# A change to a kernel

A Trainium2 kernel in Tile for eight cores. Each change is traced through the code before it is run; then its result is given, and at the end why.

## The reference

~~~python
import numpy as np
import jax
import jax.numpy as jnp
def _softmax(x, axis=-1):
    return jax.nn.softmax(x, axis=axis)
def _gelu(x):
    return jax.nn.gelu(x, approximate=True)
def _silu(x):
    return jax.nn.silu(x)
def _sigmoid(x):
    return jax.nn.sigmoid(x)
def _layernorm(x, axis=-1, eps=1e-05):
    m = jnp.mean(x, axis=axis, keepdims=True)
    v = jnp.var(x, axis=axis, keepdims=True)
    return (x - m) / jnp.sqrt(v + eps)
def _scatter_add(tgt, idx, src, axis=0):
    return tgt.at[idx].add(src)
def _segment_sum(src, seg, n):
    return jax.ops.segment_sum(src, seg, n)
kernel_name = 'mk_macaron_d1_jaxref_r8_d07b52'
def setup_float32(seed: int=0):
    np.random.seed(seed)
    _w = jnp.asarray
    def _L0_attn_setup():
        import jax, jax.numpy as jnp
        import numpy as np
        import math
        DIM = 128
        NUM_HEADS = 16
        BATCH = 2
        SEQ = 256
        def _get_attention_slopes(n):
            def pow2_slopes(n):
                start = 2 ** (-2 ** (-(math.log2(n) - 3)))
                return [start * start ** i for i in range(n)]
            if math.log2(n).is_integer():
                return pow2_slopes(n)
            c = 2 ** math.floor(math.log2(n))
            return pow2_slopes(c) + _get_attention_slopes(2 * c)[0::2][:n - c]
        key = jax.random.key(0)
        k1, k2, k3 = jax.random.split(key, 3)
        x = jax.random.normal(k1, (BATCH, SEQ, DIM), dtype=jnp.float32)
        w_qkv = jax.random.normal(k2, (DIM, 3 * DIM), dtype=jnp.float32) / np.sqrt(DIM)
        w_proj = jax.random.normal(k3, (DIM, DIM), dtype=jnp.float32) / np.sqrt(DIM)
        return {'x': x, 'w_qkv': w_qkv, 'w_proj': w_proj}
    _L0_attn_in = _L0_attn_setup()
    def _L0_ffn_setup():
        import jax, jax.numpy as jnp
        import numpy as np
        D_MODEL = 128
        HIDDEN = 256
        E_ROUTED = 14
        E_SHARED = 2
        TOP_K = 2
        EPS = 1e-09
        RMS_EPS = 1.1920929e-07
        def _ffn(xn, rw, W1, W2):
            ms = jnp.mean(xn * xn, axis=-1, keepdims=True)
            h = xn * jax.lax.rsqrt(ms + RMS_EPS) * rw
            return jax.nn.silu(h @ W1) @ W2
        key = jax.random.key(0)
        ks = jax.random.split(key, 9)
        B, T = (2, 128)
        x = jax.random.normal(ks[0], (B, T, D_MODEL), dtype=jnp.float32)
        router_w = jax.random.normal(ks[1], (D_MODEL, E_ROUTED), dtype=jnp.float32) * 0.006
        rms_w = jnp.ones((E_ROUTED, D_MODEL), dtype=jnp.float32)
        w1 = jax.random.normal(ks[2], (E_ROUTED, D_MODEL, HIDDEN), dtype=jnp.float32) * 0.02
        w2 = jax.random.normal(ks[3], (E_ROUTED, HIDDEN, D_MODEL), dtype=jnp.float32) * 0.02
        rms_w_s = jnp.ones((E_SHARED, D_MODEL), dtype=jnp.float32)
        w1_s = jax.random.normal(ks[4], (E_SHARED, D_MODEL, HIDDEN), dtype=jnp.float32) * 0.02
        w2_s = jax.random.normal(ks[5], (E_SHARED, HIDDEN, D_MODEL), dtype=jnp.float32) * 0.02
        return {'x': x, 'router_w': router_w, 'rms_w': rms_w, 'w1': w1, 'w2': w2, 'rms_w_s': rms_w_s, 'w1_s': w1_s, 'w2_s': w2_s}
    _L0_ffn_in = _L0_ffn_setup()
    _d = {'L0_attn_x': _L0_attn_in['x'], 'L0_attn_w_qkv': _L0_attn_in['w_qkv'], 'L0_attn_w_proj': _L0_attn_in['w_proj'], 'L0_ffn_router_w': _L0_ffn_in['router_w'], 'L0_ffn_rms_w': _L0_ffn_in['rms_w'], 'L0_ffn_w1': _L0_ffn_in['w1'], 'L0_ffn_w2': _L0_ffn_in['w2'], 'L0_ffn_rms_w_s': _L0_ffn_in['rms_w_s'], 'L0_ffn_w1_s': _L0_ffn_in['w1_s'], 'L0_ffn_w2_s': _L0_ffn_in['w2_s']}
    _x0 = _d['L0_attn_x']
    _d['L0_attn_x'] = jax.random.normal(jax.random.fold_in(jax.random.key(0), 1), (4, 1024, 128), dtype=_x0.dtype)
    del _x0
    return _d
def reference_float32(L0_attn_x, L0_attn_w_qkv, L0_attn_w_proj, L0_ffn_router_w, L0_ffn_rms_w, L0_ffn_w1, L0_ffn_w2, L0_ffn_rms_w_s, L0_ffn_w1_s, L0_ffn_w2_s):
    def _L0_attn_ref(x, w_qkv, w_proj):
        import jax, jax.numpy as jnp
        import numpy as np
        import math
        DIM = 128
        NUM_HEADS = 16
        BATCH = 2
        SEQ = 256
        def _get_attention_slopes(n):
            def pow2_slopes(n):
                start = 2 ** (-2 ** (-(math.log2(n) - 3)))
                return [start * start ** i for i in range(n)]
            if math.log2(n).is_integer():
                return pow2_slopes(n)
            c = 2 ** math.floor(math.log2(n))
            return pow2_slopes(c) + _get_attention_slopes(2 * c)[0::2][:n - c]
        B, N, D = x.shape
        H = NUM_HEADS
        Dh = D // H
        qkv = x @ w_qkv
        q, k, v = jnp.split(qkv, 3, axis=-1)
        split_heads = lambda t: t.reshape(B, N, H, Dh).transpose(0, 2, 1, 3)
        q, k, v = (split_heads(q), split_heads(k), split_heads(v))
        scale = Dh ** (-0.5)
        att = jnp.einsum('bhnd,bhmd->bhnm', q, k) * scale
        slopes = jnp.asarray(_get_attention_slopes(H), dtype=att.dtype)
        pos_bias = slopes[None, :, None, None] * jnp.arange(N, dtype=att.dtype)[None, None, None, :]
        att = att + pos_bias
        big_neg = jnp.finfo(att.dtype).min
        causal = jnp.tril(jnp.ones((N, N), dtype=bool))[None, None]
        att = jnp.where(causal, att, big_neg)
        att = jax.nn.softmax(att, axis=-1)
        out = jnp.einsum('bhnm,bhmd->bhnd', att, v)
        out = out.transpose(0, 2, 1, 3).reshape(B, N, D)
        return out @ w_proj
    def _L0_ffn_ref(x, router_w, rms_w, w1, w2, rms_w_s, w1_s, w2_s):
        import jax, jax.numpy as jnp
        import numpy as np
        D_MODEL = 128
        HIDDEN = 256
        E_ROUTED = 14
        E_SHARED = 2
        TOP_K = 2
        EPS = 1e-09
        RMS_EPS = 1.1920929e-07
        def _ffn(xn, rw, W1, W2):
            ms = jnp.mean(xn * xn, axis=-1, keepdims=True)
            h = xn * jax.lax.rsqrt(ms + RMS_EPS) * rw
            return jax.nn.silu(h @ W1) @ W2
        B, T, D = x.shape
        N = B * T
        xf = x.reshape(N, D)
        gates = jax.nn.softmax(xf @ router_w, axis=-1)
        top_v, top_i = jax.lax.top_k(gates, TOP_K)
        masked = jnp.zeros_like(gates).at[jnp.arange(N)[:, None], top_i].set(top_v)
        masked = masked / (masked.sum(axis=-1, keepdims=True) + EPS)
        routed = jax.vmap(lambda rw_, W1_, W2_: _ffn(xf, rw_, W1_, W2_))(rms_w, w1, w2)
        routed_out = jnp.einsum('end,ne->nd', routed, masked)
        shared = jax.vmap(lambda rw_, W1_, W2_: _ffn(xf, rw_, W1_, W2_))(rms_w_s, w1_s, w2_s).sum(0)
        return (routed_out + shared).reshape(B, T, D)
    x = L0_attn_x
    x = x + 0.5 * _L0_ffn_ref(_layernorm(x, axis=-1), L0_ffn_router_w, L0_ffn_rms_w, L0_ffn_w1, L0_ffn_w2, L0_ffn_rms_w_s, L0_ffn_w1_s, L0_ffn_w2_s)
    x = x + _L0_attn_ref(_layernorm(x, axis=-1), L0_attn_w_qkv, L0_attn_w_proj)
    x = x + 0.5 * _L0_ffn_ref(_layernorm(x, axis=-1), L0_ffn_router_w, L0_ffn_rms_w, L0_ffn_w1, L0_ffn_w2, L0_ffn_rms_w_s, L0_ffn_w1_s, L0_ffn_w2_s)
    return x
_drawn_inputs = setup_float32
def setup_float32(seed=0):
    import zlib
    import numpy as np
    out = dict(_drawn_inputs(seed))
    spreads = {'L0_ffn_rms_w': (1.0, 0.6), 'L0_ffn_rms_w_s': (1.0, 0.6)}
    factors = {}
    for name, (base, spread) in spreads.items():
        noise = np.random.default_rng([zlib.crc32(name.encode()), seed]).standard_normal(out[name].shape)
        drawn = base * np.exp(spread * noise) if base else spread * noise
        out[name] = jnp.asarray(drawn.astype(out[name].dtype))
    for name, factor in factors.items():
        out[name] = (out[name] * factor).astype(out[name].dtype)
    return out
def setup_inputs():
    return {k: jnp.asarray(v).astype(jnp.bfloat16) for k, v in setup_float32(0).items()}
def reference(**inputs):
    out = reference_float32(**{k: v.astype(jnp.float32) for k, v in inputs.items()})
    return jax.tree.map(lambda v: v.astype(jnp.bfloat16), out)
~~~

## The kernel

This version passes the check below. Parts that the changes do not touch are left out, as marked.

~~~python
import math
import ml_dtypes
import numpy as np
import concourse.bass as bass
from concourse import mybir
from concourse.libnrt import PhysicalAddress, get_dma_mask_from_physical, logical_to_physical_core_id
F32 = mybir.dt.float32
BF16 = mybir.dt.bfloat16
U32 = mybir.dt.uint32
ACT = mybir.ActivationFunctionType
ALU = mybir.AluOpType
AX = mybir.AxisListType
EPS = 1e-5
RMS_EPS = 1.1920929e-07
GATE_EPS = 1e-9
NODE = 128
CHIP = 8
H, DH = 16, 8
FAR = -1024.0
EXP_RANGE = 82.0
SHIFT = -3.0
SCALE = DH ** -0.5
def input_shard_spec():
    return {"L0_attn_x": (("core_a", "core_b"), None, None)}
def _bf(a):
    return np.asarray(a, np.float32).astype(ml_dtypes.bfloat16)
def _split3(v):
    v = np.asarray(v, np.float64)
    hi = _bf(v).astype(np.float64)
    mid = _bf(v - hi).astype(np.float64)
    lo = _bf(v - hi - mid).astype(np.float64)
    return hi, mid, lo
# ... lines 33 to 80 left out
def kernel(tc, ins, outs):
# ... lines 82 to 106 left out
    ):
        class Bank:
            def __init__(self, tag, offset, bufs):
                self.kw = dict(tag=tag, offset=offset, bufs=bufs)
            def tile(self, shape, dtype, name):
                return ps.tile(shape, dtype, name=name, **self.kw)
# ... lines 113 to 116 left out
        pacc = Bank("acc", 12288, 1)
        pm = Bank("m", 14336, 1)
        xall = bp.tile([128, 4, 2, 128], BF16, name="xall")
        nc.sync.dma_start(xall[:], x_in[0].rearrange("(t p two) d -> p t two d", two=2, p=128))
        rms_b = cp.tile([16, 128], BF16, name="rms_b")
        nc.scalar.dma_start(rms_b[0:2, :], ins["L0_ffn_rms_w_s"][:])
        w1 = bp.tile([128, 16, 256], BF16, name="w1")
        w2 = bp.tile([128, 16, 2, 128], BF16, name="w2")
        nc.sync.dma_start(w1[:, 0:2], ins["L0_ffn_w1_s"][:].rearrange("e d f -> d e f"))
        nc.scalar.dma_start(rms_b[2:16, :], ins["L0_ffn_rms_w"][:])
        idb = cp.tile([128, 128], BF16, name="idb")
        nc.scalar.dma_start(idb[:], idb_d[:])
        nc.sync.dma_start(w1[:, 2:6], ins["L0_ffn_w1"][0:4].rearrange("e d f -> d e f"))
        idf = cp.tile([128, 128], F32, name="idf")
        nc.scalar.dma_start(idf[:], idf_d[:])
        rw_b = cp.tile([128, 14], BF16, name="rw_b")
        nc.scalar.dma_start(rw_b[:], ins["L0_ffn_router_w"][:])
        misc = cp.tile([128, 24], F32, name="misc")
        nc.scalar.dma_start(misc[:], misc_d[:])
        tl = cp.tile([128, 8], F32, name="tl")
        nc.vector.memset(tl[:], 0.0)
        nc.scalar.activation(tl[:], tl[:], ACT.Silu)
        warm = cp.tile([128, 512], BF16, name="warm")
        nc.vector.memset(warm[:], 0.0)
        half = cp.tile([128, 2], F32, name="half")
        nc.gpsimd.memset(half[:], -0.5)
        vaug = bp.tile([128, 8, 16, 32], BF16, name="vaug")
        nc.gpsimd.memset(vaug[:], 1.0)
        obuf = bp.tile([128, 4, 4, 2, 128], BF16, name="obuf")
        nc.vector.memset(obuf[:], 0.0)
        xt = bp.tile([128, 4, 128], BF16, name="xt")
# ... lines 148 to 153 left out
        wqkv = bp.tile([128, 3, 4, 4, 8], BF16, name="wqkv")
        nc.sync.dma_start(wqkv[:], ins["L0_attn_w_qkv"][:].rearrange("d (t g r k) -> d t g r k", t=3, g=4, r=4))
        qc = bp.tile([128, 4, 512], BF16, name="qc")
        nc.sync.dma_start(qc[:], qc_d[:][bass.ds(par, 1)].squeeze(0))
        kc = bp.tile([128, 2, 512], BF16, name="kc")
        nc.sync.dma_start(kc[:], kc_d[:].rearrange("two p (s n) -> two p s n", s=2)[bass.ds(par, 1)].squeeze(0))
        sc = cp.tile([128, 8], F32, name="sc")
        nc.sync.dma_start(sc[:], sc_d[:])
        gtab = cp.tile([128, 130], F32, name="gtab")
        nc.sync.dma_start(gtab[:], gt_d[:])
        mk = cp.tile([128, 64], BF16, name="mk")
        nc.sync.dma_start(mk[:], mk_d[:][bass.ds(par, 1)].squeeze(0))
        wpj = bp.tile([128, 128], BF16, name="wpj")
        nc.sync.dma_start(wpj[:], ins["L0_attn_w_proj"][:])
        def warmup(n):
            for _ in range(n):
                wz = pz.tile([128, 2, 512], F32, name="wz")
                nc.tensor.matmul(wz[:, 0], warm[:, 0:128], warm[:], start=True, stop=True)
        rmsT = cp.tile([128, 16], F32, name="rmsT")
        w1s = bp.tile([128, 16, 256], BF16, name="w1s")
        wqa = bp.tile([128, 2, 4, 4, 32], BF16, name="wqa")
        hown = bp.tile([128, 2, 256], BF16, name="hown")
        hpeer = bp.tile([128, 2, 256], BF16, name="hpeer")
        kaug = bp.tile([128, 4, 2, 512], BF16, name="kaug")
        qaug = bp.tile([128, 4, 512], BF16, name="qaug")
        x1 = bp.tile([128, 4, 128], F32, name="x1")
        x2 = bp.tile([128, 4, 128], F32, name="x2")
        def prep_w1(e, eng):
            eng.tensor_scalar(w1s[:, e], w1[:, e], rmsT[:, e:e + 1], None, ALU.mult)
        def ln_stats(src, n):
            mv = wp.tile([128, n, 2], F32, name="mv%d" % n)
            st = wp.tile([128, n, 6], F32, name="st%d" % n)
            for t in range(n):
                nc.vector.bn_stats(st[:, t], src[:, t])
            for t in range(n):
                nc.vector.bn_aggr(mv[:, t], st[:, t])
            return mv
        class Pre:
            pass
        def g_norm(p, src, n):
            mv = ln_stats(src, n)
            ab = wp.tile([128, 2, n], F32, name="ab%d" % n)
            nc.vector.tensor_scalar(ab[:, 1], mv[:, :, 1], 1.0 + RMS_EPS, RMS_EPS * EPS, ALU.mult, ALU.add)
            pw = wp.tile([128, 2, n], F32, name="pw%d" % n)
            nc.gpsimd.tensor_tensor(pw[:, 1], ab[:, 1], half[:, 0:n], ALU.pow)
            nc.vector.tensor_scalar(ab[:, 0], mv[:, :, 1], EPS, None, ALU.add)
            nc.gpsimd.tensor_tensor(pw[:, 0], ab[:, 0], half[:, 0:n], ALU.pow)
            yield
            xs = wp.tile([128, n, 128], F32, name="xs%d" % n)
            for t in range(n):
                nc.vector.tensor_scalar(xs[:, t], src[:, t], mv[:, t, 0:1], pw[:, 1, t:t + 1], ALU.subtract, ALU.mult)
            yield
            tp = pm.tile([128, n, 128], F32, name="tp%d" % n)
            for t in range(n):
                nc.tensor.transpose(tp[:, t], xs[:, t], idf[:])
            h16 = wp.tile([128, 128 * n], BF16, name="h16")
            p.h16 = h16[:]
            tpf = tp[:].rearrange("p t n -> p (t n)")
            nc.vector.tensor_copy(h16[:], tpf)
            p.lo = wp.tile([128, 128 * n], BF16, name="lo%d" % n)
            nc.vector.tensor_tensor(p.lo[:], tpf, h16[:], ALU.subtract)
            yield
            p.n = n
            p.hi = h16
            p.ir = wp.tile([128, n], F32, name="ir%d" % n)
            nc.vector.tensor_tensor(p.ir[:], pw[:, 0], ab[:, 1], ALU.mult)
            nc.vector.tensor_tensor(p.ir[:], p.ir[:], pw[:, 1], ALU.mult)
        def g_gates(p):
            n = p.n
            W = lambda shape, dt, name: wp.tile(shape, dt, name="%s_%d" % (name, n))
            lp = pm.tile([128, n, 14], F32, name="lp%d" % n)
            for t in range(n):
                nc.tensor.matmul(lp[:, t], p.hi[:, 128 * t:128 * t + 128], rw_b[:], start=True, stop=False)
                nc.tensor.matmul(lp[:, t], p.lo[:, 128 * t:128 * t + 128], rw_b[:], start=False, stop=True)
            lg = W([128, n, 14], F32, "lg")
            nc.vector.tensor_tensor(lg[:], lp[:], p.ir[:].unsqueeze(2).to_broadcast([128, n, 14]), ALU.mult)
            m8 = W([128, n, 8], F32, "m8")
            i8 = W([128, n, 8], U32, "i8")
            for t in range(n):
                nc.vector.max(m8[:, t], lg[:, t])
            ee = W([128, n, 2, 14], F32, "ee")
            d = W([128, n, 14], F32, "d")
            nc.vector.tensor_tensor(d[:], lg[:], m8[:, :, 0:1].to_broadcast([128, n, 14]), ALU.subtract)
            for t in range(n):
                nc.vector.max_index(i8[:, t], m8[:, t], lg[:, t])
            yield
            th = W([128, n, 14], F32, "th")
            nc.scalar.activation(th[:], d[:], ACT.Tanh, scale=0.5)
            idx = W([128, n, 2], F32, "idx")
            nc.vector.tensor_copy(idx[:], i8[:, :, 0:2])
            io = misc[:, 0:14].unsqueeze(1).to_broadcast([128, n, 14])
            o1 = W([128, n, 14], F32, "o1")
            o2 = W([128, n, 14], F32, "o2")
            nc.vector.tensor_tensor(o1[:], io, idx[:, :, 0:1].to_broadcast([128, n, 14]), ALU.is_equal)
            nc.vector.tensor_tensor(o2[:], io, idx[:, :, 1:2].to_broadcast([128, n, 14]), ALU.is_equal)
            yield
            nc.vector.tensor_scalar(th[:], th[:], -1.0, 1.0, ALU.mult, ALU.add)
            nc.vector.tensor_tensor(o1[:], o1[:], o2[:], ALU.add)
            rc = W([128, n, 14], F32, "rc")
            nc.vector.reciprocal(rc[:], th[:])
            nc.vector.tensor_scalar(ee[:, :, 0], rc[:], 2.0, -1.0, ALU.mult, ALU.add)
            nc.vector.tensor_tensor(ee[:, :, 1], ee[:, :, 0], o1[:], ALU.mult)
            yield
            sm = W([128, n, 2], F32, "sm")
            nc.vector.tensor_reduce(sm[:], ee[:], AX.X, ALU.add)
            dn = W([128, n], F32, "dn")
            nc.vector.scalar_tensor_tensor(dn[:], sm[:, :, 0], GATE_EPS, sm[:, :, 1], ALU.mult, ALU.add)
            nc.vector.reciprocal(dn[:], dn[:])
            p.gt = gp_.tile([128, n, 16], F32, name="gt")
            nc.vector.memset(p.gt[:, :, 0:2], 0.5)
            nc.vector.scalar_tensor_tensor(p.gt[:, :, 2:16], ee[:, :, 1], 0.5, dn[:].unsqueeze(2).to_broadcast([128, n, 14]), ALU.mult, ALU.mult)
        def run(*gens):
            for g in gens:
                for _ in g:
                    pass
        def u_z(k, h16):
            z = pz.tile([128, 2, 2, 256], F32, name="z")
            for e in range(2):
                for c in range(2):
                    nc.tensor.matmul(z[:, e, c], w1s[:, 2 * k + e, c::2], h16, start=True, stop=True)
            a = ap_.tile([128, 2, 2, 256], BF16, name="a")
            nc.scalar.activation(a[:], z[:], ACT.Silu)
            return a
        def u_ye(k, a):
            ye = pye.tile([128, 2, 2, 128], F32, name="ye")
            for t in range(2):
                for e in range(2):
                    for c in range(2):
                        nc.tensor.matmul(
                            ye[:, t, e], a[:, e, c, 128 * t:128 * t + 128], w2[:, 2 * k + e, c],
                            start=(t == 0 and e == 0 and c == 0), stop=(c == 1), skip_group_check=True,
                        )
            return ye
        class Ffn:
            def __init__(self, s, y, xin, dst, pooled, first=False):
                self.s, self.y, self.xin, self.dst, self.pooled = s, y, xin, dst, pooled
                self.late = []
                self.first = s == 0 or first
                self.c = xin if not pooled else None
                self.acc = None
            def prod(self, k, ye, gt, act=False):
                gv = gt[:, :, 2 * k:2 * k + 2].unsqueeze(3).to_broadcast([128, 2, 2, 128])
                if k in self.pooled:
                    pr = gp_.tile([128, 2, 2, 128], F32, name="prf")
                    if act:
                        for t in range(2):
                            for e in range(2):
                                nc.scalar.activation(pr[:, t, e], ye[:, t, e], ACT.Copy, scale=gt[:, t, 2 * k + e:2 * k + e + 1])
                    else:
                        nc.vector.tensor_tensor(pr[:], ye[:], gv, ALU.mult)
                    if self.acc is None:
                        self.acc = pr
                    else:
                        nc.gpsimd.tensor_tensor(self.acc[:], self.acc[:], pr[:], ALU.add)
                    if k == self.pooled[-1]:
                        self.c = wp.tile([128, 2, 128], F32, name="cpool")
                        nc.gpsimd.tensor_tensor(self.c[:], self.acc[:, :, 0], self.xin, ALU.add)
                        nc.gpsimd.tensor_tensor(self.dst if k == 7 else self.c[:], self.c[:], self.acc[:, :, 1], ALU.add)
                else:
                    pr = gp_.tile([128, 2, 2, 128], BF16, name="prb")
                    nc.vector.tensor_tensor(pr[:], ye[:], gv, ALU.mult)
                    self.late.append((k, pr))
            def accum(self):
                for k, pr in self.late:
                    for e in range(2):
                        nc.tensor.matmul(self.y, idb[:], pr[:, :, e], start=self.first, stop=True, skip_group_check=True)
                        self.first = False
                self.late = []
            def fold(self):
                if 7 in self.pooled:
                    return
                self.accum()
                nc.vector.tensor_tensor(self.dst, self.y, self.c if not self.pooled else self.c[:], ALU.add)
        def g_attn_h(s):
            mv = ln_stats(x1[:, 2 * s:2 * s + 2], 2)
            va = wp.tile([128, 2], F32, name="va")
            nc.vector.tensor_scalar(va[:], mv[:, :, 1], EPS, None, ALU.add)
            rs = wp.tile([128, 2], F32, name="rs")
            nc.gpsimd.tensor_tensor(rs[:], va[:], half[:], ALU.pow)
            yield
            hn = wp.tile([128, 2, 128], BF16, name="hn")
            for t in range(2):
                nc.vector.tensor_scalar(hn[:, t], x1[:, 2 * s + t], mv[:, t, 0:1], rs[:, t:t + 1], ALU.subtract, ALU.mult)
            yield
            tp = pm.tile([128, 256], BF16, name="tpb")
            for t in range(2):
                nc.tensor.transpose(tp[:, 128 * t:128 * t + 128], hn[:, t], idb[:])
            nc.vector.tensor_copy(hown[:, s], tp[:])
        def phys(logical):
            return logical_to_physical_core_id(logical, 0, trn_type="TRN2")
        def engines(src, dst, n, skip=0):
            free = get_dma_mask_from_physical(src, dst)
            got = [e for e in range(16) if free >> e & 1][skip:skip + n]
            assert len(got) == n, (src, dst, free)
            return sum(1 << e for e in got)
        def send_peer(cc, s):
            for arm in tc.SwitchCoreId([mybir.EngineType.Pool], n=NODE):
                me = arm.pa.phys
                base = arm.logical - arm.logical % CHIP
                peer = phys(base + ((arm.logical % CHIP) ^ 1))
                pa = PhysicalAddress.from_phys(peer)
                cc.remote_dma(
                    hpeer[:, s], hown[:, s], remote_sem=cc.sems[s], pid=pa.pnc, routing_id=pa.rid,
                    dma_engine_mask=engines(me, peer, 8),
                )
            cc.wait_inc(cc.sems[s], 8, acquire=[hpeer[:, s]])
        def send_root(cc, fin, *parts):
            for arm in tc.SwitchCoreId([mybir.EngineType.Pool], n=NODE):
                me = arm.pa.phys
                rank = arm.logical % CHIP
                root = phys(arm.logical - rank)
                pa = PhysicalAddress.from_phys(root)
                for sem, ts in parts:
                    ne = 8 // len(ts)
                    for i, t in enumerate(ts):
                        cc.remote_dma(
                            obuf[:, t, rank // 2, rank % 2], fin[:, t % 2], remote_sem=sem, pid=pa.pnc, routing_id=pa.rid,
                            dma_engine_mask=engines(me, root, ne, ne * i),
                        )
                if rank == 0:
                    for sem, ts in parts:
                        cc.wait_inc(sem, 64, acquire=[obuf[:, ts[0]:ts[-1] + 1]])
        def ho(s):
            return hown[:, s].rearrange("p (a n) -> p a n", a=4)
        def hp(s):
            return hpeer[:, s].rearrange("p (a n) -> p a n", a=4)
        def do_q(s, g):
            qp = pm.tile([128, 256], F32, name="qp")
            nc.tensor.matmul(qp[:], wqa[:, 0, g].rearrange("d r k -> d (r k)"), hown[:, s], start=True, stop=True)
            nc.vector.tensor_tensor(qaug[:, g, 256 * s:256 * s + 256], qp[:], qc[:, g, 256 * s:256 * s + 256], ALU.add)
        def put_k(kp, s, g, last):
            wk = wqa[:, 1, g].rearrange("d r k -> d (r k)")
            nc.tensor.matmul(kp[:, :, 0], wk, ho(s), start=True, stop=last, skip_group_check=True)
            nc.tensor.matmul(kp[:, :, 1], wk, hp(s), start=False, stop=last, skip_group_check=True)
        def do_k(s, g):
            kp = pm.tile([128, 4, 2, 64], F32, name="kp")
            put_k(kp[:], s, g, True)
            nc.vector.scalar_tensor_tensor(
                kaug[:, g, s], kp[:].rearrange("p a b n -> p (a b n)"), sc[:, 4 + g:5 + g], kc[:, s], ALU.add, ALU.add)
        def do_v(s):
            wv = wqkv[:, 2].rearrange("d g r k -> d (g r k)")
            vp = pm.tile([128, 4, 16, 8], F32, name="vp")
            for i, hx in enumerate((ho(s), hp(s))):
                for b in range(4):
                    nc.tensor.matmul(vp[64 * i:64 * i + 64, b].rearrange("p h k -> p (h k)"), hx[:, b], wv, start=True, stop=True, tile_position=(0, 64 * i))
            nc.vector.tensor_copy(vaug[:, 4 * s:4 * s + 4, :, 0:8].rearrange("p b h k -> p (b h) k"), vp[:].rearrange("p b h k -> p (b h) k"))
        def s_units(s, gs):
            b = 4 * s
            units = []
            for g in gs:
                if s:
                    units.append((512, [(g, 0, 0, 256, 0), (g, 1, 0, 256, 256)], False))
                    units.append((512, [(g, 2, 0, 256, 0), (g, 3, 0, 256, 256)], False))
                units.append((512, [
                    (g, b, 0, 64, 192), (g, b + 1, 64, 64, 128), (g, b + 2, 128, 64, 64), (g, b + 3, 192, 64, 0),
                    (g, b, 64, 192, 256), (g, b + 2, 192, 64, 448)], True))
            units.append((256, [(gs[0], b + 1, 128, 128, 0), (gs[1], b + 1, 128, 128, 128)], False))
            return units
        def pv_pieces(pieces, masked):
            if not masked:
                return pieces
            g, kb, q0, w, o = pieces[0]
            return [(g, kb, 0, 256, o)] + pieces[1:4] + pieces[5:]
        def attention(done):
            units = []
            for s in range(2):
                for gs in ((0, 1), (2, 3)):
                    us = s_units(s, gs)
                    for n, u in enumerate(us):
                        units.append((s, gs, n, len(us), u))
            accs = {}
            seen = set()
            pend = []
            def pv(item):
                s, gs, n, tot, (wid, pieces, masked), P = item
                if (s, gs[0]) not in accs:
                    pair = pacc.tile([128, 2, 256], F32, name="acc")
                    for n2, g in enumerate(gs):
                        accs[(s, g)] = pair[:, n2]
                for g, kb, q0, w, o in pv_pieces(pieces, masked):
                    for r in range(4):
                        nc.tensor.matmul(
                            accs[(s, g)][32 * r:32 * r + 32, q0:q0 + w], vaug[:, kb, 4 * g + r], P[r // 2][:, r % 2, o:o + w],
                            start=(s, gs, r) not in seen, stop=(n == tot - 1),
                            tile_position=(0, 32 * r), skip_group_check=True,
                        )
                        seen.add((s, gs, r))
                if n == tot - 1:
                    for g in gs:
                        ab = wp.tile([128, 256], BF16, name="accs%d" % g)
                        nc.vector.tensor_copy(ab[:], accs[(s, g)])
                        done[(s, g)] = ab
            for i, (s, gs, n, tot, u) in enumerate(units):
                wid, pieces, masked = u
                S = []
                for j in range(2):
                    S.append(pSa[j if i < 3 else (2 * i + j + 2) % 3].tile([128, 2, 512], F32, name="S"))
                for g, kb, q0, w, o in pieces:
                    for r in range(4):
                        nr = 32 if q0 + 256 * s == 64 * kb else 16
                        kr = kaug[32 * r:32 * r + nr, g, kb // 4, 128 * (kb % 4):128 * (kb % 4) + 128]
                        nc.tensor.matmul(
                            S[r // 2][:, r % 2, o:o + w], kr, qaug[32 * r:32 * r + nr, g, 256 * s + q0:256 * s + q0 + w],
                            start=True, stop=True, tile_position=(32 * r, 0),
                        )
                while len(pend) > (3 if i < 9 else 2 if i < 16 else 1):
                    pv(pend.pop(0))
                P = [pp_.tile([128, 2, 512], BF16, name="P") for _ in range(2)]
                for j in range(2):
                    nc.scalar.activation(P[j][:, :, 0:wid], S[j][:, :, 0:wid], ACT.Exp, scale=SCALE)
                    yield 2 * i + j
                    if masked:
                        v = P[j][:, :, 0:256].rearrange("p i (a n) -> p i a n", a=4)
                        eng = nc.gpsimd if j and s == 0 else nc.vector
                        eng.tensor_tensor(v, v, mk[:].unsqueeze(1).unsqueeze(1).to_broadcast([128, 2, 4, 64]), ALU.mult)
                pend.append((s, gs, n, tot, u, P))
            yield -2
            while pend:
                pv(pend.pop(0))
                yield -1
        def g_out(s, done):
            tp = pm.tile([128, 2, 16, 32], BF16, name="otp")
            for t in range(2):
                for g in range(4):
                    nc.tensor.transpose(tp[:, t, 4 * g:4 * g + 4].rearrange("p r k -> p (r k)"), done[(s, g)][:, 128 * t:128 * t + 128], idb[:])
            rec = wp.tile([128, 2, 16, 1], F32, name="rec")
            nc.vector.reciprocal(rec[:], tp[:, :, :, 8:9])
            o_ = wp.tile([128, 2, 16, 8], BF16, name="o_")
            nc.vector.tensor_tensor(o_[:], tp[:, :, :, 0:8], rec[:].to_broadcast([128, 2, 16, 8]), ALU.mult)
            os_ = [o_[:, 0], o_[:, 1]]
            yield
            tq = pm.tile([128, 2, 128], BF16, name="tq")
            for t in range(2):
                nc.tensor.transpose(tq[:, t], os_[t].rearrange("p h k -> p (h k)"), idb[:])
            oT = wp.tile([128, 2, 128], BF16, name="oT")
            nc.vector.tensor_copy(oT[:], tq[:])
            yield
            pp = pm.tile([128, 2, 128], F32, name="pp")
            for t in range(2):
                nc.tensor.matmul(pp[:, t], oT[:, t], wpj[:], start=True, stop=True)
            nc.vector.tensor_tensor(x2[:, 2 * s:2 * s + 2], pp[:], x1[:, 2 * s:2 * s + 2], ALU.add)
            yield
        flag = cp.tile([1, 1], mybir.dt.int32, name="flag")
        def g_guard():
            wq = wqkv[:, 0].rearrange("d g r k -> d (g r k)")
            wk = wqkv[:, 1].rearrange("d g r k -> d (g r k)")
            blk = gtab[:, 0:128]
            wv = wqkv[:, 2].rearrange("d g r k -> d (g r k)")
            pg = pm.tile([128, 3, 128], F32, name="pg")
            for j, w in enumerate((wq, wk, wv)):
                nc.tensor.matmul(pg[:, j], w, w, start=True, stop=True)
            gb = wp.tile([128, 3, 128], BF16, name="gb")
            nc.vector.tensor_tensor(gb[:], pg[:], blk.unsqueeze(1).to_broadcast([128, 3, 128]), ALU.mult)
            yield
            top = wp.tile([128, 1], F32, name="top")
            nc.vector.tensor_reduce(top[:], gb[:].rearrange("p a b -> p (a b)"), AX.X, ALU.max, apply_absolute_value=True)
            cur = None
            for lvl in range(3):
                pa = pm.tile([128, 2, 128], F32, name="pa")
                if lvl == 0:
                    nc.tensor.matmul(pa[:, 0], gb[:, 0], gb[:, 1], start=True, stop=True)
                    nc.tensor.matmul(pa[:, 1], gb[:, 1], gb[:, 0], start=True, stop=True)
                else:
                    nc.tensor.matmul(pa[:, 0], cur[:, 1], cur[:, 0], start=True, stop=True)
                    nc.tensor.matmul(pa[:, 1], cur[:, 0], cur[:, 1], start=True, stop=True)
                cur = wp.tile([128, 2, 128], BF16 if lvl < 2 else F32, name="gp%d" % lvl)
                nc.scalar.copy(cur[:], pa[:])
                yield
            pr = wp.tile([128, 128], F32, name="gpr")
            nc.gpsimd.tensor_tensor(pr[:], cur[:, 0], cur[:, 1], ALU.mult)
            rs_ = wp.tile([128, 1], F32, name="grs")
            nc.vector.tensor_reduce(rs_[:], pr[:], AX.X, ALU.add)
            yield
            ph = pm.tile([128, 1], F32, name="ph")
            nc.tensor.matmul(ph[:], blk, rs_[:], start=True, stop=True)
            b1 = wp.tile([128, 1], F32, name="gb1")
            nc.vector.tensor_scalar(b1[:], ph[:], gtab[:, 128:129], None, ALU.is_gt)
            bad = wp.tile([128, 1], F32, name="gbad")
            nc.vector.scalar_tensor_tensor(bad[:], top[:], 16.0, b1[:], ALU.is_ge, ALU.add)
            yield
            pf = pm.tile([1, 1], F32, name="pf")
            nc.tensor.matmul(pf[:], bad[:], gtab[:, 129:130], start=True, stop=True)
            nc.vector.tensor_copy(flag[:], pf[:])
        def slow_attention():
            tkb = bp.tile([128, 1024], F32, name="tkb")
            nc.sync.dma_start(tkb[:], tk_d[:][bass.ds(par, 1)].squeeze(0).partition_broadcast(128))
            tqb = bp.tile([128, 4], F32, name="tqb")
            nc.sync.dma_start(tqb[:], tq_d[:][bass.ds(par, 1)].squeeze(0))
            far = bp.tile([128, 4, 1024], BF16, name="far")
            for t in range(4):
                nc.vector.tensor_scalar(far[:, t], tkb[:], tqb[:, t:t + 1], -1e30, ALU.is_gt, ALU.mult)
            for s in range(2):
                do_v(s)
            osl = bp.tile([128, 4, 16, 8], BF16, name="osl")
            for g in range(4):
                qf = bp.tile([128, 512], F32, name="qf")
                kf = bp.tile([128, 2, 512], F32, name="kf")
                for s in range(2):
                    qp = pm.tile([128, 256], F32, name="qp")
                    nc.tensor.matmul(qp[:], wqa[:, 0, g].rearrange("d r k -> d (r k)"), hown[:, s], start=True, stop=True)
                    nc.vector.tensor_copy(qf[:, 256 * s:256 * s + 256], qp[:])
                    kp = pm.tile([128, 4, 2, 64], F32, name="kp")
                    put_k(kp[:], s, g, True)
                    nc.vector.tensor_copy(kf[:, s], kp[:].rearrange("p a b n -> p (a b n)"))
                for r in range(4):
                    h = 4 * g + r
                    for t in range(4):
                        nk = 256 * (t + 1)
                        S = pS.tile([128, 2, 512], F32, name="S")
# ... lines 563 to 567 left out
                        fb = wp.tile([128, 1024], F32, name="fb")
                        nc.vector.scalar_tensor_tensor(fb[:, 0:nk], tkb[:, 0:nk], float(slopes[h]), far[:, t, 0:nk], ALU.mult, ALU.add)
                        nc.vector.scalar_tensor_tensor(
                            fb[:, 0:nk], S[:].rearrange("p a b -> p (a b)")[:, 0:nk], SCALE, fb[:, 0:nk], ALU.mult, ALU.add)
                        nm = wp.tile([128, 1], F32, name="nm")
                        nc.vector.tensor_reduce(nm[:], fb[:, 0:nk], AX.X, ALU.max, negate=True)
                        pf_ = wp.tile([128, 1024], BF16, name="pfb")
                        nc.scalar.activation(pf_[:, 0:nk], fb[:, 0:nk], ACT.Exp, bias=nm[:])
                        acc = pacc.tile([128, 32], F32, name="acc")
                        for kb in range(2 * t + 2):
                            pt = pm.tile([128, 128], BF16, name="pt")
                            nc.tensor.transpose(pt[:], pf_[:, 128 * kb:128 * kb + 128], idb[:])
                            pts = wp.tile([128, 128], BF16, name="pts")
                            nc.vector.tensor_copy(pts[:], pt[:])
                            nc.tensor.matmul(acc[:], pts[:], vaug[:, kb, h], start=(kb == 0), stop=(kb == 2 * t + 1))
                        rc_ = wp.tile([128, 1], F32, name="rcs")
                        nc.vector.reciprocal(rc_[:], acc[:, 8:9])
                        nc.vector.tensor_scalar(osl[:, t, h], acc[:, 0:8], rc_[:], None, ALU.mult)
            for t in range(4):
                tq_ = pm.tile([128, 128], BF16, name="tq")
                nc.tensor.transpose(tq_[:], osl[:, t].rearrange("p h k -> p (h k)"), idb[:])
                oT = wp.tile([128, 128], BF16, name="oTs")
                nc.vector.tensor_copy(oT[:], tq_[:])
                pp = pm.tile([128, 128], F32, name="pp")
                nc.tensor.matmul(pp[:], oT[:], wpj[:], start=True, stop=True)
                nc.vector.tensor_tensor(x2[:, t], pp[:], x1[:, t], ALU.add)
        def chain(*gens):
            for g in gens:
                yield from g
        ov = out[:].rearrange("b (t p q) d -> p t b (q d)", t=4, q=2)
        ENG = {mybir.EngineType.Activation, mybir.EngineType.PE, mybir.EngineType.DVE, mybir.EngineType.Pool}
        with tc.collective(
            replica_groups=[list(range(8))], shared_outs=[hpeer[:], obuf[:]], sems=5,
        ) as cc:
            P1 = Pre(), Pre()
            seq = [(s, k) for s in range(2) for k in range(8)]
            with tc.manual_schedule(engines=ENG):
                nc.vector.tensor_copy(xt[:], xall[:, :, bass.ds(parv, 1)].squeeze(2))
                warmup(8)
                rmp = pm.tile([128, 16], BF16, name="rmp")
                nc.tensor.transpose(rmp[:], rms_b[:], idb[0:16, 0:16])
                warmup(5)
                nc.scalar.copy(rmsT[:], rmp[:])
                for e in range(4):
                    nc.scalar.activation(w1s[:, e], w1[:, e], ACT.Copy, scale=rmsT[:, e:e + 1])
                a = []
                def z_next():
                    s, k = seq[len(a)]
                    a.append(u_z(k, P1[s].h16))
                nA, nB = (g_norm(P1[s], xt[:, 2 * s:2 * s + 2], 2) for s in range(2))
                gA, gB = (g_gates(P1[s]) for s in range(2))
                next(nA)
                warmup(2)
                next(nA)
                prep_w1(4, nc.vector)
                prep_w1(5, nc.vector)
                for e in range(10, 13):
                    prep_w1(e, nc.gpsimd)
                next(nA)
                z_next()
                run(nA)
                next(gA)
                z_next()
                prep_w1(6, nc.vector)
                prep_w1(7, nc.vector)
                next(gA)
                next(nB)
                for e in range(13, 16):
                    prep_w1(e, nc.gpsimd)
                nc.gpsimd.memset(wqa[:], 0.0)
                for t in range(2):
                    nc.gpsimd.tensor_copy(wqa[:, t, :, :, 0:8], wqkv[:, t])
                z_next()
                z_next()
                next(gA)
                prep_w1(8, nc.vector)
                prep_w1(9, nc.vector)
                run(gA)
                late_pre = chain(nB, gB)
                ye = {}
                yt = pacc.tile([128, 2, 2, 128], F32, name="y")
                F = [Ffn(s, yt[:, s], xt[:, 2 * s:2 * s + 2], x1[:, 2 * s:2 * s + 2], (1, 2, 3)) for s in range(2)]
                def do_ye(n):
                    ye[n] = u_ye(seq[n][1], a[n])
                LATE = (5, 6, 7)
                upto = (6, 7, 8, 9, 10, 11, 11, 12, 13, 14, 15, 16)
                def step(n):
                    if n + 1 < 8 + LATE[0] and n + 1 not in ye:
                        do_ye(n + 1)
                    s, k = seq[n]
                    F[s].accum()
                    F[s].prod(k, ye[n], P1[s].gt, n in (2, 3))
                    while len(a) < (upto[n] if n < 12 else 16):
                        z_next()
                        if len(a) == 16:
                            nc.scalar.activation(tl[:], a[15][:, 0, 0, 0:8], ACT.Exp)
                    next(late_pre, None)
                    if 3 <= n <= 8 or n in (11, 12):
                        next(guard, None)
                do_ye(0)
                z_next()
                guard = g_guard()
                for n in range(9):
                    step(n)
                F[0].fold()
                hA = g_attn_h(0)
                next(hA)
                step(9)
                next(hA)
                run(hA)
                step(10)
            send_peer(cc, 0)
            with tc.manual_schedule(engines=ENG):
                do_q(0, 0)
                step(11)
                do_q(0, 1)
                step(12)
                run(guard)
                do_k(0, 0)
                F[1].fold()
            fin = [wp.tile([128, 2, 128], BF16, name="fin") for _ in range(2)]
            def ffn2(P2, a2, f):
                ys = []
                def f_z():
                    s, k = seq[len(a2)]
                    a2.append(u_z(k, P2[s].h16))
                yt2 = pacc.tile([128, 2, 2, 128], F32, name="y")
                F2 = [Ffn(s, yt2[:, s], x2[:, 2 * s:2 * s + 2], fin[s][:], ((0, 1, 2, 3, 4, 5), (0, 1, 2))[s], True) for s in range(2)]
                def f_ye(n):
                    ys.append((n, u_ye(seq[n][1], a2[n])))
                def f_prod():
                    n, ye_ = ys.pop(0)
                    s, k = seq[n]
                    F2[s].accum()
                    F2[s].prod(k, ye_, P2[s].gt, s == 0 and k in (4,6))
                    if k == 7:
                        F2[s].fold()
                        return True
                for n in range(15):
                    for _ in range(2 if n in (1, 5) else 1):
                        next(f, None)
                    while len(a2) < min(16, n + 3):
                        f_z()
                    f_ye(n)
                    if len(ys) > 1:
                        if f_prod():
# ... lines 714 to 716 left out
                for i in range(2):
                    y = pye.tile([128, 2, 128], F32, name="yel")
                    for e in range(2):
                        for c in range(2):
                            nc.tensor.matmul(
                                y[:, e], a2[15][:, e, c, 128 * i:128 * i + 128], w2[:, 14 + e, c],
                                start=(e == 0 and c == 0), stop=(c == 1), skip_group_check=True)
                    yl.append(y)
                F2[1].accum()
                cf = wp.tile([128, 2, 128], F32, name="cf")
                nc.vector.tensor_tensor(cf[:], yt2[:, 1], F2[1].c[:], ALU.add)
                for i in range(2):
                    for e in range(2):
                        nc.vector.scalar_tensor_tensor(
                            fin[1][:, i] if e else cf[:, i], yl[i][:, e], P2[1].gt[:, i, 14 + e:15 + e], cf[:, i], ALU.mult, ALU.add)
            def late_ffn():
                y = pacc.tile([128, 2, 128], F32, name="yl")
                G = Ffn(0, y[:], x1[:, 2:4], x1[:, 2:4], ())
                for k in LATE:
                    ye_ = u_ye(k, a[8 + k])
                    G.accum()
                    G.prod(k, ye_, P1[1].gt)
                    yield
                G.fold()
            def fast():
                p0, p1 = Pre(), Pre()
                done = {}
                a2 = []
                att = attention(done)
                cc.rebase()
                with tc.manual_schedule(engines=ENG):
                    L = late_ffn()
                    for i in att:
                        if i == 0:
                            do_k(0, 1)
                            next(L)
                        elif i == 2:
                            do_q(0, 2)
                            next(L)
                        elif i == 3:
                            do_k(0, 2)
                        elif i == 4:
                            do_q(0, 3)
                            next(L)
                        elif i == 5:
                            run(L)
                            hB = g_attn_h(1)
                            next(hB)
                        elif i == 6:
                            do_k(0, 3)
                        elif i == 7:
                            next(hB)
                            do_v(0)
                        elif i == 8:
                            run(hB)
                            break
                send_peer(cc, 1)
                with tc.manual_schedule(engines=ENG):
                    f = None
                    def z2():
                        s, k = seq[len(a2)]
                        a2.append(u_z(k, p0.h16))
                    for i in att:
                        if i in QH:
                            do_q(1, QH.index(i))
                        elif i == VH:
                            do_v(1)
                        elif i in KH:
                            do_k(1, KH.index(i))
                        if i == 19:
                            f = chain(g_out(0, done), g_norm(p0, x2[:, 0:2], 2), g_gates(p0))
                        elif i == -2:
                            nc.scalar.activation(tl[:], tl[:], ACT.Silu)
                            run(f)
                        if f and i % 2 == 1 and i > 0:
                            next(f, None)
                    f = chain(g_out(1, done), g_norm(p1, x2[:, 2:4], 2), g_gates(p1))
                    z2()
                    next(f)
                    z2()
                    G = ffn2((p0, p1), a2, f)
                    next(G)
                send_root(cc, fin[0], (cc.sems[2], (0, 1)))
                with tc.manual_schedule(engines=ENG):
                    run(G)
                send_root(cc, fin[1], (cc.sems[3], (2,)), (cc.sems[4], (3,)))
            def slow():
                L = late_ffn()
                run(L)
                run(g_attn_h(1))
                send_peer(cc, 1)
                slow_attention()
                p0, p1 = Pre(), Pre()
                run(g_norm(p0, x2[:, 0:2], 2), g_gates(p0))
                run(g_norm(p1, x2[:, 2:4], 2), g_gates(p1))
                G = ffn2((p0, p1), [], iter(()))
                next(G)
                send_root(cc, fin[0], (cc.sems[2], (0, 1)))
                run(G)
                send_root(cc, fin[1], (cc.sems[3], (2,)), (cc.sems[4], (3,)))
            QH = (9, 11, 22, 28)
            VH = 15
            KH = (13, 17, 26, 32)
            unsafe = nc.values_load(flag[0:1, 0:1], min_val=0, max_val=256)
            with tc.If(unsafe == 0, preferred_fallthrough_block=True) as arms:
                fast()
            with arms.Else():
                slow()
            for t in range(4):
                (nc.scalar if t == 3 else nc.sync).dma_start(ov[:, t], obuf[:, t].rearrange("p b q d -> p b (q d)"))
~~~

## The check

Each version is built for the chip and then run in the instruction-level simulator with its race detector on. The run must end, and the outputs must be finite and agree with the reference within bounds. A version can fail by a data race, a semaphore race, a deadlock, NaN or inf, wrong values, a read of memory that it has not written, or a refusal by the build. The simulator fills memory that was never written with NaN and refuses most reads of bytes that still belong to an earlier tile. Tile gives a tile its slot at its first write; tiles of one tag take their slots in the order in which the code first writes them, while other ready work may be reordered; a deadlock over slots is found when the kernel is built.

## Change 1, to the kernel above

~~~diff
--- before.py
+++ after.py
@@ -441,7 +441,10 @@
                 if n == tot - 1:
                     for g in gs:
                         ab = wp.tile([128, 256], BF16, name="accs%d" % g)
-                        nc.vector.tensor_copy(ab[:], accs[(s, g)])
+                        if s and g == 3:
+                            nc.scalar.copy(ab[:], accs[(s, g)])
+                        else:
+                            nc.vector.tensor_copy(ab[:], accs[(s, g)])
                         done[(s, g)] = ab
             for i, (s, gs, n, tot, u) in enumerate(units):
                 wid, pieces, masked = u
@@ -471,15 +474,17 @@
             while pend:
                 pv(pend.pop(0))
                 yield -1
-        def g_out(s, done):
-            tp = pm.tile([128, 2, 16, 32], BF16, name="otp")
+        def half_out(s, done, o_, hf):
+            tp = pm.tile([128, 2, 8, 32], BF16, name="otp")
             for t in range(2):
-                for g in range(4):
-                    nc.tensor.transpose(tp[:, t, 4 * g:4 * g + 4].rearrange("p r k -> p (r k)"), done[(s, g)][:, 128 * t:128 * t + 128], idb[:])
-            rec = wp.tile([128, 2, 16, 1], F32, name="rec")
+                for g in range(2):
+                    nc.tensor.transpose(
+                        tp[:, t, 4 * g:4 * g + 4].rearrange("p r k -> p (r k)"), done[(s, 2 * hf + g)][:, 128 * t:128 * t + 128], idb[:])
+            rec = wp.tile([128, 2, 8, 1], F32, name="rec")
             nc.vector.reciprocal(rec[:], tp[:, :, :, 8:9])
-            o_ = wp.tile([128, 2, 16, 8], BF16, name="o_")
-            nc.vector.tensor_tensor(o_[:], tp[:, :, :, 0:8], rec[:].to_broadcast([128, 2, 16, 8]), ALU.mult)
+            nc.vector.tensor_tensor(o_[:, :, 8 * hf:8 * hf + 8], tp[:, :, :, 0:8], rec[:].to_broadcast([128, 2, 8, 8]), ALU.mult)
+        def g_out(s, done, o_):
+            half_out(s, done, o_, 1)
             os_ = [o_[:, 0], o_[:, 1]]
             yield
             tq = pm.tile([128, 2, 128], BF16, name="tq")
@@ -662,7 +667,7 @@
                         if len(a) == 16:
                             nc.scalar.activation(tl[:], a[15][:, 0, 0, 0:8], ACT.Exp)
                     next(late_pre, None)
-                    if 3 <= n <= 8 or n in (11, 12):
+                    if n in (1, 3, 5, 7, 9, 10, 11):
                         next(guard, None)
                 do_ye(0)
                 z_next()
@@ -757,17 +762,17 @@
                             do_k(0, 2)
                         elif i == 4:
                             do_q(0, 3)
+                        elif i == 6:
+                            do_k(0, 3)
                             next(L)
-                        elif i == 5:
+                        elif i == 7:
                             run(L)
                             hB = g_attn_h(1)
                             next(hB)
-                        elif i == 6:
-                            do_k(0, 3)
-                        elif i == 7:
+                        elif i == 8:
+                            do_v(0)
                             next(hB)
-                            do_v(0)
-                        elif i == 8:
+                        elif i == 9:
                             run(hB)
                             break
                 send_peer(cc, 1)
@@ -783,14 +788,20 @@
                             do_v(1)
                         elif i in KH:
                             do_k(1, KH.index(i))
+                        if i == 15:
+                            o0 = wp.tile([128, 2, 16, 8], BF16, name="o_")
+                            half_out(0, done, o0, 0)
+                        if i == 36:
+                            o1 = wp.tile([128, 2, 16, 8], BF16, name="o_")
+                            half_out(1, done, o1, 0)
                         if i == 19:
-                            f = chain(g_out(0, done), g_norm(p0, x2[:, 0:2], 2), g_gates(p0))
+                            f = chain(g_out(0, done, o0), g_norm(p0, x2[:, 0:2], 2), g_gates(p0))
                         elif i == -2:
                             nc.scalar.activation(tl[:], tl[:], ACT.Silu)
                             run(f)
                         if f and i % 2 == 1 and i > 0:
                             next(f, None)
-                    f = chain(g_out(1, done), g_norm(p1, x2[:, 2:4], 2), g_gates(p1))
+                    f = chain(g_out(1, done, o1), g_norm(p1, x2[:, 2:4], 2), g_gates(p1))
                     z2()
                     next(f)
                     z2()
@@ -814,9 +825,9 @@
                 send_root(cc, fin[0], (cc.sems[2], (0, 1)))
                 run(G)
                 send_root(cc, fin[1], (cc.sems[3], (2,)), (cc.sems[4], (3,)))
-            QH = (9, 11, 22, 28)
-            VH = 15
-            KH = (13, 17, 26, 32)
+            QH = (10, 12, 22, 28)
+            VH = 18
+            KH = (14, 17, 26, 32)
             unsafe = nc.values_load(flag[0:1, 0:1], min_val=0, max_val=256)
             with tc.If(unsafe == 0, preferred_fallthrough_block=True) as arms:
                 fast()
~~~

### Trace

1. The diff, hunk by hunk.
   - `pv`: the evacuation of accumulator (s=1, g=3) moves from VectorE to `nc.scalar.copy`. It reads the "acc" bank and writes `accs3`.
   - `g_out` is split. `half_out` uses a [128,2,8,32] BF16 `otp` in bank "m", `rec` becomes [128,2,8,1], and `o_` is passed in.
   - `step`: the guard steps move to n in (1,3,5,7,9,10,11).
   - First attention loop: the third `next(L)` moves to 6, `run(L)` and hB to 7, `do_v(0)` to 8, and `run(hB)` with the break to 9.
   - Second loop: `half_out` at 15 and 36, with `o0` and `o1` in `wp`.
   - QH becomes (10,12,22,28), VH 18 and KH (14,17,26,32).

2. Schedule of `attention`, needed for everything else. For s=0, `s_units` gives one masked unit for each of two g plus one mixed unit, so 3 units per pair and 6 in all. For s=1 it gives 3 per g plus one, so 7 per pair and 14 in all. There are 20 units, and unit i yields 2i and 2i+1, hence 0..39. In each unit the order is: S matmuls, then `while len(pend) > (3 if i < 9 ...): pv(pend.pop(0))`, then the Exp and `yield 2 * i + j`, and finally `pend.append`. On entering unit i, `pend` holds the i earlier items less those popped: 0, 1, 2, 3 for units 0..3, then 4 at unit 4. So 4 > 3 pops item 0 at unit 4, item 1 at unit 5, item 2 at unit 6, item 3 at unit 7 and item 4 at unit 8. At unit 9 the threshold is 2 and items 5 and 6 go. Then come item 7 at unit 10, 8 at unit 11, 12 at unit 15, and 13 and 14 at unit 16.

3. `nc.scalar.copy(ab[:], accs[(s, g)])`. Is it legal, and is it ordered? ScalarE may read PSUM, and the output is BF16 in SBUF. The g=2 half of the same bank is read by VectorE, and the Trainium skill's PSUM page makes two engines on one bank × quadrant a collision. Both halves come from one tile, `pair`, and Tile serializes any same-bank pair of two engines within a tensor. That serialization closes the concern.

4. `half_out`. Size: 2·8·32·2 = 1024 bytes, within a 2 KiB bank. The transposes write `tp[:, t, 4g:4g+4]`, which is 128 BF16 columns with g in 0..1, so 4 blocks fill the tile. `rec` broadcasts to [128,2,8,8], matching `o_[:, :, 8*hf:8*hf+8]`. With hf=0 and hf=1 all 16 heads of `o_` are written before `os_` is transposed. VectorE takes one PSUM input and `rec` from SBUF. The operands are legal.

5. Are `done` entries present when `half_out` reads them? `done[(0,0)]` and `done[(0,1)]` come from item 2 at unit 6; yield 15 belongs to unit 7. `done[(0,2)]` and `done[(0,3)]` come from item 5 at unit 9, before yield 18; `f` starts at 19. `done[(1,0)]` and `done[(1,1)]` come from item 12 at unit 15; yield 36 is unit 18. The rest of s=1 arrives in the drain before the final `g_out`. No KeyError and no early read.

6. `o0` and `o1` share a name in `wp`, whose depth is left out. Could one slot deadlock? `o0` is last read by the `tq` transposes, which the second `next(f)` issues at yield 21. `o1` is first written at 36, so even one slot is free in time.

7. Guard. `g_guard` yields 1 + 3 + 1 + 1 = 6 times. Seven `next` calls with a default exhaust it by n=11, and the later `run(guard)` adds nothing. `guard = g_guard()` is made before `step(0)`, so n=1 finds it. `flag` is still written before `values_load`.

8. `late_ffn` holds `yl` in the one "acc" slot. The three `next(L)` calls at 0, 2 and 6 handle k=5, 6, 7, and `run(L)` at 7 folds. The first `pair` write is the pv of item 0 at unit 4, after yield 7. The slot is released in program order, with no cycle.

9. Q and K moves.
   - s=0: `do_k(0,3)` stays at 6, ahead of unit 4, the first with g=3.
   - s=1 queries: `do_q(1,0)` at 10 (unit 5) precedes unit 6; `do_q(1,1)` at 12 precedes unit 9; 22 precedes 13; 28 (unit 14) precedes 16.
   - s=1 keys: `do_k(1,0)` at 14 (unit 7) precedes masked unit 8; 17 precedes 11; 26 precedes 15; 32 (unit 16) precedes 18.
   - `hown[:,1]` is finished by `run(hB)` at 9 and `send_peer(cc, 1)` follows, before yield 10.

10. VH moved from 15 to 18. Which pv first reads `vaug` blocks 4..7? Items 6 and 7 use kb 0,1 and 2,3. Item 8 is masked with b=4 and is popped at unit 11. Yield 18 is in unit 9, so `do_v(1)` is in time.

11. `do_v(0)` moved from 7 to 8. Which pv first reads blocks 0..3? Item 0, popped at unit 4. Yield 8 = 2·4 + 0 comes in unit 4 after the `while` loop, because the Exp and the yield stand below it. So the matmuls of `pv(item 0)`, with `vaug[:, kb, 4 * g + r]` for g=0 and kb 0..3, are traced before `do_v(0)` writes `vaug[:, 0:4, :, 0:8]`. In the former order yield 7 was the end of unit 3, ahead of that pop. Now the read comes first in the program.

12. What does that read find? `nc.gpsimd.memset(vaug[:], 1.0)` filled the whole tile, so it is written memory and finite. Tile derives dependencies from program order: the pv reads depend on the memset, and `do_v(0)` becomes a write after those reads. That is ordered, so neither a race nor a NaN arises. Could another line put v there earlier? The only printed write of `vaug` besides the memset is `do_v`. In `fast` it is called at 8 and at VH.

13. Size of the effect. Item 0 is the masked unit of g=0, s=0; `pv_pieces` leaves kb 0 over queries 0..255, kb 1 from 64, kb 2 from 128 and 192, and kb 3 from 192. That is nearly all the keys of the first 256 queries for heads 0..3. Their columns 0..7 accumulate the sum of P, just as column 8 does, instead of P·v. Only item 2's kb 1 piece for queries 128..255 uses the real v. After `rec`, those heads give about 1 where the reference has an average of v, whose entries have mean near 0 and magnitude up to about 1. Then `wpj` spreads an error of order one over all 128 features of x2 for half of the tokens on each core.

14. Does this branch run? `fast()` is taken when `unsafe == 0`; the guard's threshold table is left out. The fast path is plainly the intended one for these inputs, and `slow()` calls `do_v` in its own order, untouched.

15. Weighing. The new ACT copy, the split output and the later VH all close. The reordering of `do_v(0)` behind the first pv is fixed by program order on every schedule. It gives finite, ordered but wrong numbers, so the forecast is a mismatch against the reference.

Verdict before the run: it gives wrong values (chance of passing: 4 in 100).

### Result

The version gave wrong values.

~~~text
AssertionError: relative error 3.573686e-01 > 2e-2
assert 0.3573686368635117 < 0.02
~~~

## Why change 1 failed

Another version passed the same check. Against the failing version:

~~~diff
--- before.py
+++ after.py
@@ -654,7 +654,7 @@
                 F = [Ffn(s, yt[:, s], xt[:, 2 * s:2 * s + 2], x1[:, 2 * s:2 * s + 2], (1, 2, 3)) for s in range(2)]
                 def do_ye(n):
                     ye[n] = u_ye(seq[n][1], a[n])
-                LATE = (5, 6, 7)
+                LATE = (6, 7)
                 upto = (6, 7, 8, 9, 10, 11, 11, 12, 13, 14, 15, 16)
                 def step(n):
                     if n + 1 < 8 + LATE[0] and n + 1 not in ye:
@@ -667,7 +667,7 @@
                         if len(a) == 16:
                             nc.scalar.activation(tl[:], a[15][:, 0, 0, 0:8], ACT.Exp)
                     next(late_pre, None)
-                    if n in (1, 3, 5, 7, 9, 10, 11):
+                    if 3 <= n <= 8 or n in (11, 12):
                         next(guard, None)
                 do_ye(0)
                 z_next()
@@ -688,6 +688,7 @@
                 do_q(0, 1)
                 step(12)
                 run(guard)
+                step(13)
                 do_k(0, 0)
                 F[1].fold()
             fin = [wp.tile([128, 2, 128], BF16, name="fin") for _ in range(2)]
@@ -762,17 +763,16 @@
                             do_k(0, 2)
                         elif i == 4:
                             do_q(0, 3)
+                            run(L)
+                        elif i == 5:
+                            hB = g_attn_h(1)
+                            next(hB)
                         elif i == 6:
                             do_k(0, 3)
-                            next(L)
                         elif i == 7:
-                            run(L)
-                            hB = g_attn_h(1)
                             next(hB)
+                            do_v(0)
                         elif i == 8:
-                            do_v(0)
-                            next(hB)
-                        elif i == 9:
                             run(hB)
                             break
                 send_peer(cc, 1)
@@ -825,9 +825,9 @@
                 send_root(cc, fin[0], (cc.sems[2], (0, 1)))
                 run(G)
                 send_root(cc, fin[1], (cc.sems[3], (2,)), (cc.sems[4], (3,)))
-            QH = (10, 12, 22, 28)
+            QH = (9, 11, 22, 28)
             VH = 18
-            KH = (14, 17, 26, 32)
+            KH = (13, 17, 26, 32)
             unsafe = nc.values_load(flag[0:1, 0:1], min_val=0, max_val=256)
             with tc.If(unsafe == 0, preferred_fallthrough_block=True) as arms:
                 fast()
~~~

The message reports finite outputs off by `3.573686e-01` against a bound of `2e-2`.

The change moved `do_v(0)` from `i == 7` to `i == 8`. Yield 8 is unit 4 with j=0, and `while len(pend) > (3 if i < 9 ...)` stands above that yield. Unit 4 enters with four pending items, so it issues `pv` of item 0 first. Those matmuls read `vaug[:, kb, 4 * g + r]` for g=0 and kb 0..3. At that point `vaug` still holds only `nc.gpsimd.memset(vaug[:], 1.0)`.

Columns 0..7 therefore accumulate the same sum of P as column 8. After the multiplication by `rec`, heads 0..3 of the s=0 queries carry ones in place of v for all the keys that item 0 covers. Item 2's kb 1 piece, and the later items, get real v.

The rule comes from the code's own program order. Tile orders the later write behind these reads, so no race arises, and the memset had written the tile, so no unwritten read or NaN arises.

In the repair, `do_v(0)` under `elif i == 7` removes the fault: yield 7 ends unit 3, before the first pop. The kernel before the change had the same protection. This is a cure. The other edits of that diff reschedule work that was already in time.

A chip would compute the same wrong numbers, because the instructions themselves carry the wrong order (not run).

The trace in hindsight. Step 11 decided it: the pop in unit 4 precedes yield 8. Recounting gives 20 units, the pops of step 2, the q and k deadlines of step 9 and the guard's 6 yields as stated.

One overstatement stands in step 13: "nearly all the keys of the first 256 queries". The piece widths in item 0 are 256 + 64 + 128 + 64 = 512, and item 2 adds 128 for kb 1, so four fifths of the piece widths. Likewise "about 1" holds whatever the softmax weights are only for queries 0..127; from 128 on, kb 1's real v is mixed in with its share of the weight. Also, "magnitude up to about 1" is a spread and not a bound: a layer-normed row times `w_qkv` has entries of unit spread, and the first query's average is v itself.

The wrong values settle step 14's doubt in favour of the fast branch, likely, since only `fast()` has this order. Step 14 rested on a left-out table.

No second fault was named.

To carry over. When calls keyed to a generator's yield numbers are shifted, place each yield against the queue pop inside the generator's body, and check that the producer is issued before the first pop that reads its buffer. A buffer prefilled with a constant hides a late producer: the result is wrong values with no race or NaN.
